# A change to a kernel

A Trainium2 kernel in raw Bass. Each change is traced through the code before it is run; then its result is given, and at the end why.

## The inputs

From the reference program:

~~~python
kernel_name = 'mk_gnn_ffn_d1_gnn_r32_d356f4'
~~~

The reference program's inputs, by name, type and shape:

~~~text
x: float32 [10000, 512]
src: int32 [10000]
dst: int32 [10000]
L0_gnn_W_self: float32 [3, 512, 512]
L0_gnn_W_neigh: float32 [3, 512, 512]
L0_gnn_b: float32 [3, 512]
L0_ffn_Wg: float32 [512, 8]
L0_ffn_W1: float32 [8, 512, 64]
L0_ffn_b1: float32 [8, 64]
L0_ffn_W2: float32 [8, 64, 512]
L0_ffn_b2: float32 [8, 512]
L0_ffn_ln_g: float32 [512]
L0_ffn_ln_b: float32 [512]
L0_ffn_out_g: float32 [512]
L0_ffn_out_b: float32 [512]
~~~

## The kernel

This version passes the check below. Parts that the changes do not touch are left out, as marked.

~~~python
from contextlib import ExitStack
import concourse.bass as bass
from concourse import mybir
ALU = mybir.AluOpType
ACT = mybir.ActivationFunctionType
AX = mybir.AxisListType
F32 = mybir.dt.float32
F16 = mybir.dt.float16
BF16 = mybir.dt.bfloat16
I32 = mybir.dt.int32
U32 = mybir.dt.uint32
P = 128
N = 10000
E = 10000
D = 512
KC = D // P
LAYERS = 3
# ... lines 18 to 20 left out
T = -(-E // EPT)
# ... lines 22 to 48 left out
GROUP = 4
# ... lines 50 to 53 left out
class Tile:
# ... lines 55 to 64 left out
    def slot(self, ring):
        return self.t % ring
    @property
    def group(self):
        return self.t // GROUP
    @property
    def place(self):
        return self.t % GROUP
    @property
    def ends_group(self):
        return self.place == GROUP - 1 or self.t == T - 1
    def landed(self, ring):
        before = self.run * ((T + ring - 1 - self.t % ring) // ring)
# ... lines 78 to 83 left out
def run_tiles(tiles, stages, run=0):
    offs = [o for o, _ in stages]
    run_steps(tiles, stages, -max(max(offs), 0), tiles - min(min(offs), 0), run)
# ... lines 87 to 95 left out
def after(eng, sem, n):
    if n > 0:
        eng.wait_ge(sem, n)
# ... lines 99 to 137 left out
        self.tr = sem("turned")
        self.ht = sem("ht")
        self.y = sem("y")
        self.yhi = sem("yhi")
        self.ylo = sem("ylo")
        self.sp = sem("own")
        self.sev = sem("self")
class FfnSems:
    def __init__(self, sem):
        self.out = [sem(f"f3_out{i}") for i in range(2)]
        self.x2 = sem("f3_x2")
        self.bnx = sem("f3_bnx")
        self.aggx = sem("f3_aggx")
        self.ssf = sem("f3_ssf")
        self.lnv = sem("f3_lnv")
        self.pw = sem("f3_pw")
        self.nb = sem("f3_nb")
        self.rest = sem("f3_rest")
        self.xn = sem("f3_xn")
        self.xhi = sem("f3_xhi")
        self.xlo = sem("f3_xlo")
        self.ht = [sem(f"f3_ht{i}") for i in range(HT_RING)]
        self.gate = sem("f3_gate")
        self.logit = sem("f3_logit")
        self.top = sem("f3_top")
        self.topi = sem("f3_topi")
        self.gap = sem("f3_gap")
        self.hot = sem("f3_hot")
        self.th = sem("f3_th")
        self.w48 = sem("f3_w48")
        self.pad = sem("f3_pad")
        self.wt = sem("f3_wt")
        self.wtt = sem("f3_wtt")
        self.up = sem("f3_up")
        self.gel = sem("f3_gel")
        self.spread = sem("f3_spread")
        self.hs = sem("f3_hs")
# ... lines 175 to 182 stand in the diff
        self.prior = [sem(f"f3_prior{i}") for i in range(2)]
        self.o = sem("f3_o")
def build(nc, x, src, dst, W_self, W_neigh, b, Wg, W1, b1, W2, b2, ln_g, ln_b, out_g, out_b, out):
    with ExitStack() as ctx:
        def sb(name, shape, dt=F32):
            return ctx.enter_context(nc.sbuf_tensor(name, shape, dt))
        def ps(name, shape, dt=F32):
            return ctx.enter_context(nc.psum_tensor(name, shape, dt))
        def sem(name):
            return ctx.enter_context(nc.semaphore(name))
        def dram(name, shape, dt):
            return nc.dram_tensor(name, shape, dt)
        Yd = [dram(f"y_rows{l}", [N, 2 * D], F16) for l in range(LAYERS)]
        Sd0 = dram("self_rows0", [N, D], F32)
        Sd = [None] + [dram(f"self_rows{l}", [SLOTS, D], F32) for l in (1, 2)]
        info = dram("node_info", [N, 2], F32)
        table = dram("slot_table", [SLOTS, 2], F32)
        NAMES = ["n0", "s0", "n1", "s1", "n2", "s2", "w1", "w2"]
        WT = {n: sb(f"w_{n}", [P, 2, KC, D], F16) for n in NAMES}
        wg16 = sb("wg16", [P, KC, 2 * EXPERTS], F16)
        b2s = sb("b2s", [P, D], F16)
        spread = sb("spread", [P, D], F16)
        iden_up = sb("iden_up", [P, P], F16)
        raw = sb("raw", [P, 2, KC, D])
        sq = sb("sq", [P, KC, D])
        ups = sb("ups", [P, 16])
        downs = sb("downs", [P, 16])
        nrm = sb("nrm", [P, 16])
        cmax = sb("cmax", [P, 16])
        bias = sb("bias", [P, LAYERS, D])
        b1b = sb("b1b", [P, D])
        ogb = sb("ogb", [P, D])
        obb = sb("obb", [P, D])
        wgr = sb("wgr", [P, KC, EXPERTS])
        wgs = sb("wgs", [P, KC, EXPERTS])
        bgb = sb("bgb", [P, EXPERTS])
        b2r = sb("b2r", [6 * EXPERTS, D])
# ... lines 220 to 227 left out
        bmat = sb("bmat", [P, KC, P])
# ... lines 229 to 264 left out
        SB = [sb(f"SB{i}", [P, D]) for i in range(2)]
# ... lines 266 to 341 left out
        ctx.enter_context(nc.allow_non_contiguous_dma(reason="the layernorm's gain and bias, as columns"))
# ... lines 343 to 345 left out
        f3 = FfnSems(sem)
        XR = [area[:, 16 * D + D * i:16 * D + D * (i + 1)] for i in range(X_RING)]
        def ring(at, n):
            return [area[:, at + D * i:at + D * (i + 1)] for i in range(n)]
        X2 = ring(0, X2_RING)
        XN = ring(16 * D, 2)
        GEL = ring(18 * D, 2)
        Z = ring(20 * D, 2)
        rawf = raw.rearrange("p a c n -> p (a c n)")
        OUT = [rawf[:, D * i:D * (i + 1)] for i in range(2)]
        FH = [rawf[:, D * (2 + i):D * (3 + i)].bitcast(F16).rearrange("p (a n) -> p a n", a=2) for i in range(2)]
        HS = [rawf[:, D * (4 + i):D * (5 + i)] for i in range(2)]
        HTR = []
        for name in ("n0", "s0"):
            flat = WT[name].rearrange("p a c n -> p (a c n)")
            HTR += [flat[:, 2 * D * i:2 * D * (i + 1)].rearrange("p (a c n) -> p a c n", a=2, c=KC) for i in range(4)]
        late = WT["n1"].rearrange("p a c n -> p (a c n)").bitcast(F32)
        late_at = [0]
        def lt(n, dt=F32, parts=P):
            at = late_at[0]
            late_at[0] = at + n
            v = late[0:parts, at:at + n]
            return v if dt is F32 else v.bitcast(dt)
        mvb = lt(4 * GROUP).rearrange("p (i t two) -> p i t two", i=2, two=2)
        vvb = lt(4 * GROUP).rearrange("p (i t two) -> p i t two", i=2, two=2)
        pwb = lt(4 * GROUP).rearrange("p (i t two) -> p i t two", i=2, two=2)
        nbb = lt(2 * GROUP).rearrange("p (i t) -> p i t", i=2)
        r2b = lt(4 * GROUP).rearrange("p (i t) -> p i t", i=4)
        ezb = lt(4 * GROUP).rearrange("p (i t) -> p i t", i=4)
        lgb = lt(2 * GROUP * EXPERTS).rearrange("p (i t e) -> p i t e", i=2, t=GROUP)
        gvb = lt(2 * GROUP * 8).rearrange("p (i t e) -> p i t e", i=2, t=GROUP)
        gib = lt(2 * GROUP * 8, U32).rearrange("p (i t e) -> p i t e", i=2, t=GROUP)
        gapb = lt(2 * GROUP).rearrange("p (i t) -> p i t", i=2)
        thb = lt(2 * GROUP).rearrange("p (i t) -> p i t", i=2)
        hotb = lt(4 * GROUP * EXPERTS).rearrange("p (i t k e) -> p i t k e", i=2, t=GROUP, k=2)
        prb = lt(2 * GROUP).rearrange("p (t k) -> p t k", k=2)
        phb = lt(GROUP, F16).rearrange("p (t k) -> p t k", k=2)
        plb = lt(2 * GROUP).rearrange("p (t k) -> p t k", k=2)
        W128 = lt(GROUP * P, F16).rearrange("p (i t n) -> p i t n", i=2, t=GROUP)
# ... lines 385 to 392 stand in the diff
        psW = psY[1]
        psO = psS
        def products(eng, acc, lhs, w, stop=True):
            n = 0
            for c in range(KC):
                for a, bpart in ((0, 0), (0, 1), (1, 0)):
                    mm = eng.matmul(acc, lhs[:, a, c, :], w[:, bpart, c, :], start=(n == 0),
                                    stop=(stop and n == 3 * KC - 1))
                    n += 1
            return mm
        @block.sync
        def _(sp):
            def load_weight(m):
                name = NAMES[m]
                if m >= 2:
                    sp.wait_ge(s_wlo, m - 1)
                    sp.wait_ge(s_whi, m - 1)
                to = raw[:, m % 2, :, :]
                if name == "w1":
                    for c in range(KC):
                        sp.dma_start(to[:, c, :].rearrange("p (e h) -> p e h", e=EXPERTS),
                                     W1[:, c * P:(c + 1) * P, :].rearrange("e p h -> p e h")).then_inc(s_wload[m % 2], 16)
                elif name == "w2":
                    w2f = W2.rearrange("e h d -> (e h) d")
                    for c in range(KC):
                        sp.dma_start(to[:, c, :], w2f[c * P:(c + 1) * P, :]).then_inc(s_wload[m % 2], 16)
                else:
                    w, l = M_OF[name]
                    for c in range(KC):
                        sp.dma_start(to[:, c, :], w[l, c * P:(c + 1) * P, :]).then_inc(s_wload[m % 2], 16)
            def small_loads():
                sp.dma_start(bcol[:, :], ln_b.rearrange("(c p) -> p c", p=P)).then_inc(s_bload, 16)
                sp.dma_start(gcol[:, :], ln_g.rearrange("(c p) -> p c", p=P)).then_inc(s_bload, 16)
                for l in range(LAYERS):
                    sp.dma_start(bias[:, l, :], b[l, :].partition_broadcast(P)).then_inc(s_bload, 16)
                sp.dma_start(b1b[:, :], b1.rearrange("e h -> (e h)").partition_broadcast(P)).then_inc(s_bload, 16)
                sp.dma_start(ogb[:, :], out_g.partition_broadcast(P)).then_inc(s_bload, 16)
                sp.dma_start(obb[:, :], out_b.partition_broadcast(P)).then_inc(s_bload, 16)
# ... lines 431 to 451 left out
            def store(t):
# ... lines 453 to 457 left out
                sp.dma_start(Sd0[bass.ds(t.t * P, rows), :], SB[t.slot(2)][0:rows, :]).then_inc(s.s2[t.slot(2)], 16)
# ... lines 459 to 461 left out
            for l in (1, 2):
# ... lines 463 to 470 left out
                def store_self(t, s=s, l=l):
                    sp.wait_ge(s.sev, (t + 1).n)
                    sp.dma_start(Sd[l][bass.ds(t.t * P, P), :], SB[t.slot(2)][:, :]).then_inc(s.s2[t.slot(2)], 16)
                if l == 1:
                    run_tiles(T, [(0, store_self)])
                else:
# ... lines 477 to 480 left out
                    run_tiles(T, [(0, store_self), (5, load_self), (2, out_bias)], 1)
# ... lines 482 to 487 left out
            def turn_x(t):
                t = t.own
                i, q = t.slot(2), t.slot(HT_RING)
                sp.wait_ge(f3.xhi, (t + 1).n)
                sp.wait_ge(f3.xlo, (t + 1).n)
                after(sp, f3.down, (t + (1 - HT_RING)).n)
# ... lines 494 to 496 left out
            run_tiles(T, [(6, load_self3), (-1, turn_x)], 2)
        @block.gpsimd
        def _(pool):
# ... lines 500 to 573 left out
            for l in (1, 2, 3):
# ... lines 575 to 581 left out
                def gather(t, s=s, l=l):
# ... lines 583 to 587 left out
                def by_node(t, s=s, l=l):
# ... lines 589 to 594 left out
                    to, frm = (Sl[i], Sd0) if l == 1 else (X[i], x)
                    pool.indirect_dma_start(to[:, :], None, frm[:, :],
                                            bass.IndirectOffsetOnAxis(ap=pinT[:, t.t:t.t + 1], axis=0),
                                            bounds_check=node_limit, oob_is_err=False
                                            ).then_inc((s.x if l == 1 else s.xg)[i], 16)
                def norm(t, s=s, l=l):
                    i = t.slot(2)
                    pool.wait_ge(s.ss, (t + 1).n)
                    after(pool, s.hlo, (t + -1).n)
                    pool.tensor_tensor(scl[:, i:i + 1], ssm[:, i:i + 1], halfpow[:, 1:2], ALU.pow).then_inc(s.sc, 1)
                def put_y(t, s=s, l=l):
                    i = t.slot(2)
                    pool.wait_ge(s.yhi, (t + 1).n)
                    pool.wait_ge(s.ylo, (t + 1).n)
                    pool.indirect_dma_start(Yd[l][:, :], bass.IndirectOffsetOnAxis(ap=poutT[:, t.t:t.t + 1], axis=0),
                                            YB[i][:, :], None, bounds_check=node_limit, oob_is_err=False
                                            ).then_inc(s.ys[i], 16)
                if l < 3:
                    st = [(6, gather), (0, put_y), (3, norm)]
                    if l == 1:
                        st.append((5, by_node))
                    run_tiles(T, st, l - 1)
            s = ph[3]
            def pow_of_group(t):
                t = t.own
                if not t.ends_group:
                    return
                g, k = t.group, t.place + 1
                i = g % 2
                pool.wait_ge(f3.lnv, g + 1)
                after(pool, f3.nb, g - 1)
                after(pool, f3.xn, GROUP * (g - 1))
                pool.tensor_tensor(pwb[:, i, 0:k, :], vvb[:, i, 0:k, :], powers[:, 0:k, :], ALU.pow).then_inc(f3.pw, 1)
            def norm3(t):
                i = t.slot(2)
                o = t.own
                pool.wait_ge(s.dv2, (t + 1).n)
                after(pool, f3.x2, (o + -1).n)
# ... lines 633 to 645 stand in the diff
                t = t.own
                i = t.slot(2)
                pool.wait_ge(f3.o, (t + 1).n)
                if t.t == 0:
                    for k in range(2):
                        pool.wait_ge(f3.prior[k], 16 * ((TN + 1 - k) // 2))
# ... lines 652 to 659 stand in the diff
        def _(act):
            act.wait_ge(s_const, 1)
            act.activation(junk[:, 0:P], ones[:, :], ACT.Square).then_inc(s_warm, 1)
            act.wait_ge(s_warm, 1)
            def squares(m):
                name = NAMES[m]
                act.wait_ge(s_wload[m % 2], 64 * (m // 2 + 1))
                if name == "w1":
                    act.wait_ge(s_wgain, 1)
                after(act, s_cn, m)
                act.activation(sqw, raw[:, m % 2, :, :], ACT.Square).then_inc(s_sq, 1)
                if name == "w2":
                    act.wait_ge(s_bload, 16 * 15)
                    act.activation(sqb2[:, :], b2r[0:EXPERTS, :], ACT.Square).then_inc(s_sqb, 1)
            def weight_hi(m):
                act.wait_ge(s_scale, m + 1)
                act.activation(WT[NAMES[m]][:, 0, :, :], raw[:, m % 2, :, :], ACT.Copy, scale=ups[:, m:m + 1]
                               ).then_inc(s_whi, 1)
            def gate_squares():
                act.wait_ge(s_wgain, 2)
                act.wait_ge(s_cn, 8)
                act.activation(sqw[:, 0, 0:KC * EXPERTS].rearrange("p (c e) -> p c e", c=KC), wgs[:, :, :], ACT.Square
                               ).then_inc(s_sq, 1)
            for m in range(N_FIRST):
                squares(m)
            s = ph[0]
            def hi0(t):
                i = t.slot(2)
                act.wait_ge(s.rr, (t + 1).n)
                after(act, s.tr, (t + -1).n)
                act.activation(HH[i][:, 0, :], R[i][:, :], ACT.Copy, scale=LN_UP).then_inc(s.hhi, 1)
            def yhi(t, l):
                i = t.slot(2)
                s = ph[l]
                act.wait_ge(s.y, (t + 1).n)
                if t.t >= 2:
                    act.wait_ge(s.ys[i], (t + -2).landed(2))
                k = Y_LN / (WUP * LN_UP) if l == 0 else Y_H / (WUP * H_UP)
                act.activation(YB[i][:, 0:D], psY[i][:, :], ACT.Copy, scale=k).then_inc(s.yhi, 1)
            def turn0(t):
# ... lines 700 to 702 left out
                act.activation(HT[i][:, :, :, :], psT[i][:, :, :, :], ACT.Copy).then_inc(s.ht, 1)
# ... lines 704 to 707 left out
            def carry_hi(t, l):
# ... lines 709 to 715 left out
                act.activation(G[o][0:1, 0:D], psA[0 if l == 3 else i][0:1, :], ACT.Copy, scale=1.0 / CARRY
# ... lines 717 to 726 left out
            def hhi(t, l):
# ... lines 728 to 732 left out
                act.activation(HH[i][:, 0, :], RR[i][:, :], ACT.Copy, scale=scl[:, i:i + 1]).then_inc(s.hhi, 1)
            def first_carry(l):
                act.wait_ge(ph[l].g[0], Tile(0, l - 1).landed(GRING))
                act.activation(G[0][0:1, :], G[0][0:1, :], ACT.Copy, scale=0.0).then_inc(ph[l].c0, 1)
            for l in (1, 2):
                first_carry(l)
                run_tiles(T, [(2, lambda t, l=l: hhi(t, l)), (0, lambda t, l=l: yhi(t, l)),
                                      (3, lambda t, l=l: carry_hi(t, l)), (3, lambda t, l=l: relu(t, l))], l - 1)
            first_carry(3)
            def carry_rest_in(t):
# ... lines 743 to 746 left out
                act.activation(G[o][0:1, D:2 * D], psA[0][0:1, :], ACT.Copy, scale=1.0 / CARRY
                               ).then_inc(ph[3].clo, 1)
            def sum_squares3(t):
                i = t.slot(2)
                act.wait_ge(ph[3].rr, (t + 1).n)
                after(act, f3.ssf, (t.own + -1).n)
                act.activation(junk[:, :], RR[i][:, :], ACT.Square, accum_out=ss[:, i:i + 1]).then_inc(ph[3].dv2, 1)
            def xn(t):
                t = t.own
                i, g = t.slot(2), t.group % 2
                act.wait_ge(f3.nb, t.group + 1)
                after(act, f3.xlo, (t + -1).n)
                act.activation(XN[i], X2[t.slot(X2_RING)], ACT.Identity, bias=nbb[:, g, t.place:t.place + 1],
                               scale=pwb[:, g, t.place, 0:1]).then_inc(f3.xn, 1)
            def xhi(t):
                t = t.own
                i = t.slot(2)
                act.wait_ge(f3.xn, (t + 1).n)
                if t.t >= 2:
                    act.wait_ge(f3.ht[(t + -2).slot(HT_RING)], (t + -2).landed(HT_RING))
                act.activation(HH[i][:, 0, :], XN[i], ACT.Copy).then_inc(f3.xhi, 1)
            def gate_tanh(t):
                t = t.own
                if not t.ends_group:
                    return
                g, k = t.group, t.place + 1
                act.wait_ge(f3.gap, g + 1)
                after(act, f3.w48, g - 1)
                act.activation(thb[:, g % 2, 0:k], gapb[:, g % 2, 0:k], ACT.Tanh, scale=0.5).then_inc(f3.th, 1)
            def weights_in(t):
                t = t.own
                i = t.slot(4)
                act.wait_ge(f3.wt, (t + 1).n)
                after(act, f3.down, (t + -3).n)
                act.activation(WTT[i][:, :], psWT[:, 0:P], ACT.Copy).then_inc(f3.wtt, 1)
            def gelu(t):
                t = t.own
                i = t.slot(2)
                act.wait_ge(f3.up, (t + 1).n)
# ... lines 786 to 791 stand in the diff
                act.wait_ge(f3.hs, (t + 1).n)
# ... lines 793 to 800 stand in the diff
            def link(ins):
                n[0] += 1
                ins.then_inc(s_dv, 1)
                dve.wait_ge(s_dv, n[0])
            dve.memset(eDi, -1).then_inc(s_epad, 1)
            dve.memset(eNi, -1).then_inc(s_epad, 1)
            dve.memset(eSi, 0).then_inc(s_epad, 1)
            dve.memset(zero, 0.0).then_inc(s_infoz, 1)
            link(dve.memset(tinit[:, :, 0:1], BIG))
            dve.memset(tinit[:, :, 1:2], 1.0).then_inc(s_infoz, 1)
            dve.wait_ge(s_const, 2)
            link(dve.tensor_copy(iden16[:, :], iden[:, :]))
            link(dve.tensor_copy(iota_row[:, :], iota_i[:, 0:P]))
            link(dve.tensor_copy(iota16[:, :], iota_i[:, 0:P]))
            link(dve.tensor_copy(ones16[:, :], ones[:, :]))
            link(dve.tensor_copy(iota127[:, :], iota_i[:, P:2 * P]))
            link(dve.tensor_copy(edge_no[:, :], iota_i[:, 2 * P:2 * P + EPT]))
            link(dve.tensor_copy(tile128[:, :], iota_i[:, 3 * P - 1:3 * P]))
            dve.tensor_copy(node_no[:, :], node_no_i[:, :]).then_inc(s_constv, 1)
            def scales(c, k):
                dve.wait_ge(s_nrm, k)
                if c == C["w1"]:
                    link(dve.tensor_reduce(small[:, 2:3], b1b[:, :], AX.X, ALU.max, apply_absolute_value=True))
                    link(dve.tensor_scalar(nrm[:, c:c + 1], small[:, 2:3], 1.0 / 32, nrm[:, c:c + 1], ALU.mult, ALU.max))
                bits = nrm[:, c:c + 1].bitcast(U32)
                link(dve.tensor_scalar(expo[:, :], bits, 0x7F800000, None, ALU.bitwise_and))
                link(dve.tensor_scalar(downs[:, c:c + 1], expo[:, :].bitcast(F32), 0.5 / WUP, None, ALU.mult))
                link(dve.tensor_scalar(ups[:, c:c + 1].bitcast(U32), expo[:, :], 0x7F800000, None, ALU.bitwise_xor))
                return dve.tensor_scalar(ups[:, c:c + 1], ups[:, c:c + 1], WUP, W2_MOST if c == C["w2"] else None,
                                         ALU.mult, *([ALU.min] if c == C["w2"] else []))
            dve.wait_ge(s_eload, 96)
            r1 = slice(0, EPT)
            link(dve.tensor_copy(eD[:, r1], eDi))
            link(dve.tensor_copy(eN[:, r1], eNi))
            link(dve.tensor_copy(eSRC[:, 1:P], eSi))
            link(dve.memset(eSRC[:, 0:1], 0.0))
            link(dve.tensor_tensor(eL[:, r1], eD[:, r1], eN[:, r1], ALU.not_equal))
            link(dve.tensor_tensor_scan(eCS[:, r1], ones[0:T, r1], eL[:, r1], 0.0, ALU.mult, ALU.add))
            link(dve.tensor_copy(stot, eCS[:, EPT - 1:EPT]))
            link(dve.tensor_tensor(eEX[:, r1], eCS[:, r1], eL[:, r1], ALU.subtract))
            link(dve.tensor_scalar(eT1[:, r1], eEX[:, r1], stot, None, ALU.is_lt))
            link(dve.scalar_tensor_tensor(eCOL[:, 1:P], eEX[:, r1], 1.0, eT1[:, r1], ALU.add, ALU.mult))
# ... lines 843 to 853 left out
            def edges():
# ... lines 855 to 857 left out
                link(dve.tensor_tensor(eDEG[:, 1:P], edge_no[0:T, :], eT1[:, r1], ALU.subtract))
                link(dve.memset(eDEG[:, 0:1], 1.0))
                link(dve.tensor_scalar(eSLOT[:, :], eCOL[:, :], tile128[0:T, 0:1], None, ALU.add))
                link(dve.scalar_tensor_tensor(eDST[:, 1:P], eD[:, r1], -BIG, eL[:, r1], ALU.add, ALU.mult))
                link(dve.memset(eDST[:, 0:1], 0.0))
                dve.tensor_scalar(eDST[:, :], eDST[:, :], BIG, None, ALU.add).then_inc(s_tab, 1)
# ... lines 864 to 872 left out
            def bias_columns():
                dve.wait_ge(s_bload, 16 * 15)
                for c in range(KC):
                    link(dve.tensor_scalar(bmat[:, c, :], ones[:, :], bcol[:, c:c + 1], None, ALU.mult))
# ... lines 877 to 883 left out
            def weight_lo(m):
# ... lines 885 to 887 left out
                dve.scalar_tensor_tensor(parts[:, 1, :, :].rearrange("p c n -> p (c n)"),
                                         raw[:, m % 2, :, :].rearrange("p c n -> p (c n)"), ups[:, m:m + 1],
                                         parts[:, 0, :, :].rearrange("p c n -> p (c n)"),
                                         ALU.mult, ALU.subtract).then_inc(s_wlo, 1)
            def gain():
# ... lines 893 to 896 left out
                link(dve.tensor_tensor(b1b[:, :], psA[1][:, :], b1b[:, :], ALU.add))
# ... lines 898 to 909 left out
            def gate_parts():
                link(scales(CG, 9))
                link(dve.tensor_scalar(wg16[:, :, 0:EXPERTS], wgs[:, :, :], ups[:, CG:CG + 1], None, ALU.mult))
                link(dve.scalar_tensor_tensor(wg16[:, :, EXPERTS:2 * EXPERTS], wgs[:, :, :], ups[:, CG:CG + 1],
                                              wg16[:, :, 0:EXPERTS], ALU.mult, ALU.subtract))
                c1 = C["w1"]
                link(dve.tensor_scalar(small[:, 3:4], nrm[:, c1:c1 + 1], ROOT_D, small[:, 2:3], ALU.mult, ALU.add))
# ... lines 917 to 921 left out
            def bias1_parts():
# ... lines 923 to 929 left out
                link(dve.tensor_tensor(sq[0:2, 1, :], sq[0:2, 0, :], b1h, ALU.subtract))
                link(dve.tensor_scalar(sq[0:2, 2, :], b1h, iden[0:2, 0:1], None, ALU.mult))
                link(dve.scalar_tensor_tensor(b1s[0:2, :], sq[0:2, 1, :], iden[0:2, 1:2], sq[0:2, 2, :], ALU.mult, ALU.add))
# ... lines 933 to 946 left out
            def bias2_parts():
# ... lines 948 to 962 left out
                link(dve.scalar_tensor_tensor(lo48, b2r[:, :], ups[0:rows, at], b2h, ALU.mult, ALU.subtract))
                link(dve.tensor_scalar(hi48, b2h, rowmask[:, 0:1], None, ALU.mult))
                link(dve.tensor_scalar(small[0:rows, 4:5], rowmask[:, 0:1], -1.0, 1.0, ALU.mult, ALU.add))
                link(dve.scalar_tensor_tensor(b2s[0:rows, :], lo48, small[0:rows, 4:5], hi48, ALU.mult, ALU.add))
# ... lines 967 to 973 left out
            def stats0(t):
# ... lines 975 to 977 left out
                dve.bn_stats(st6[:, :], XR[i]).then_inc(s.r, 1)
                dve.wait_ge(s.r, (t + 1).n)
                after(dve, s.rr, (t + (1 - X_RING)).n)
                dve.bn_aggr(mv[:, i, :], st6[:, :]).then_inc(s.dv, 1)
                dve.wait_ge(s.dv, (t + 1).n)
                after(dve, s.sc, (t + (1 - X_RING)).n)
                dve.tensor_scalar(ssm[:, i:i + 1], mv[:, i, 1:2], LN_EPS, None, ALU.add).then_inc(s.ss, 1)
            def norm0(t):
# ... lines 986 to 989 left out
                dve.tensor_scalar(R[i][:, :], XR[q], mv[:, q, 0:1], scl[:, q:q + 1], ALU.subtract, ALU.mult
                                  ).then_inc(s.rr, 1)
            def lo0(t):
# ... lines 993 to 995 left out
                dve.scalar_tensor_tensor(HH[i][:, 1, :], R[i][:, :], LN_UP, HH[i][:, 0, :], ALU.mult, ALU.subtract
# ... lines 997 to 1003 left out
            def ylo(t, l):
# ... lines 1005 to 1008 left out
                dve.scalar_tensor_tensor(YB[i][:, D:2 * D], psY[i][:, :], k, YB[i][:, 0:D], ALU.mult, ALU.subtract
                                         ).then_inc(s.ylo, 1)
            def sev(t, l):
# ... lines 1012 to 1017 left out
                dve.scalar_tensor_tensor(SB[i][:, :], psS[i][:, :], downs[:, c:c + 1], bias[:, l, :],
                                         ALU.mult, ALU.add).then_inc(s.sev, 1)
            def unplaced_nodes():
# ... lines 1021 to 1025 left out
                link(dve.tensor_tensor_scan(nCZ, ones[0:NP_, 0:NF], nZ, 0.0, ALU.mult, ALU.add))
                dve.tensor_copy(small[0:NP_, 5:6], nCZ[:, NF - 1:NF]).then_inc(s_tab, 1)
            def node_ranks():
                dve.wait_ge(s_tabp, 4)
                link(dve.tensor_copy(small[0:NP_, 6:7], psA[1][0:NP_, 0:1]))
                link(dve.tensor_scalar(S1, psA[1][0:NP_, 1:1 + T], 1.0, None, ALU.add))
                link(dve.tensor_tensor(Fj, iota127[0:NP_, 0:T], psA[1][0:NP_, 1 + T:1 + 2 * T], ALU.subtract))
                link(dve.tensor_tensor(nR, nCZ, nZ, ALU.subtract))
                link(dve.tensor_scalar(nR, nR, small[0:NP_, 6:7], None, ALU.add))
            def free_slots(t):
                at = (t + -STEP_SLOTS).t * NODES_A_STEP
                for k in range(at, min(at + NODES_A_STEP, NF)):
                    c = k - at
                    dve.scalar_tensor_tensor(junk[0:NP_, c * T:(c + 1) * T] if c < 6 else free_junk, Fj, nR[:, k:k + 1], S1,
                                             ALU.is_le, ALU.mult, accum_out=nSL[:, k:k + 1]).then_inc(s_free, 1)
            def slots_by_node():
                dve.wait_ge(s_free, NF)
                link(dve.tensor_tensor(nSL, nSL, nR, ALU.add))
                link(dve.tensor_tensor(nSL, nSL, nZ, ALU.mult))
                link(dve.tensor_tensor(nSL, nSL, nI[:, :, 0], ALU.add))
# ... lines 1046 to 1091 left out
            def carry_lo(t, l):
# ... lines 1093 to 1097 left out
                dve.scalar_tensor_tensor(G[o][0:1, D:2 * D], psA[0 if l == 3 else i][0:1, :], 1.0 / CARRY,
                                         G[o][0:1, 0:D], ALU.mult, ALU.subtract).then_inc(s.clo, 1)
            def combine(t, l):
# ... lines 1101 to 1110 left out
                dve.scalar_tensor_tensor(R[i][:, :], psA[0 if l == 3 else i][:, :], invs[:, l - 1, t.t:t.t + 1],
                                         Sl[i][:, :], ALU.mult, ALU.add).then_inc(s.r, 1)
            def sum_squares(t, l):
# ... lines 1114 to 1116 left out
                dve.scalar_tensor_tensor(junk[:, :], R[i][:, :], 0.0, R[i][:, :], ALU.max, ALU.mult,
                                         accum_out=ss[:, i:i + 1]).then_inc(s.dv2, 1)
# ... lines 1119 to 1125 left out
            def hlo(t, l):
# ... lines 1127 to 1129 left out
                dve.scalar_tensor_tensor(HH[i][:, 1, :], RR[i][:, :], scl[:, i:i + 1], HH[i][:, 0, :],
                                         ALU.mult, ALU.subtract).then_inc(s.hlo, 1)
            for l in (1, 2):
                run_tiles(T, [(5, lambda t, l=l: one_hot(t, l)), (1, lambda t, l=l: turn(t, l)),
# ... lines 1134 to 1138 left out
            def x2(t):
# ... lines 1140 to 1145 left out
                dve.scalar_tensor_tensor(X2[q], RR[i][:, :], scl[:, i:i + 1], X[i][:, :], ALU.mult, ALU.add
                                         ).then_inc(f3.x2, 1)
            def x2_stats(t):
                t = t.own
                dve.wait_ge(f3.x2, (t + 1).n)
                dve.bn_stats(st6[:, :], X2[t.slot(X2_RING)]).then_inc(f3.bnx, 1)
            def x2_mean_var(t):
                t = t.own
                dve.wait_ge(f3.bnx, (t + 1).n)
                dve.bn_aggr(mvb[:, t.group % 2, t.place, :], st6[:, :]).then_inc(f3.aggx, 1)
            def group_vars(t):
# ... lines 1157 to 1159 left out
                g, k = t.group, t.place + 1
# ... lines 1161 to 1163 left out
                dve.tensor_scalar(vvb[:, i, 0:k, 0], mvb[:, i, 0:k, 1], (1.0 + LN_EPS) / LN_UP ** 2, (LN_EPS / LN_UP) ** 2,
                                  ALU.mult, ALU.add)
                dve.tensor_scalar(vvb[:, i, 0:k, 1], mvb[:, i, 0:k, 1], LN_EPS, None, ALU.add).then_inc(f3.lnv, 1)
            def group_scales(t):
# ... lines 1168 to 1170 left out
                g, k = t.group, t.place + 1
                i, q = g % 2, g % 4
                dve.wait_ge(f3.pw, g + 1)
                after(dve, f3.xn, GROUP * (g - 1))
                after(dve, f3.zv, GROUP * (g - 3))
                link(dve.scalar_tensor_tensor(r2b[:, q, 0:k], pwb[:, i, 0:k, 1], 0.5 * CONF_UP / LN_UP, pwb[:, i, 0:k, 0],
                                              ALU.mult, ALU.mult))
                dve.scalar_tensor_tensor(ezb[:, q, 0:k], r2b[:, q, 0:k], downs[:, FINAL:FINAL + 1], r2b[:, q, 0:k],
# ... lines 1179 to 1181 left out
            def xlo(t):
                t = t.own
                i = t.slot(2)
                dve.wait_ge(f3.xhi, (t + 1).n)
                dve.tensor_tensor(HH[i][:, 1, :], XN[i], HH[i][:, 0, :], ALU.subtract).then_inc(f3.xlo, 1)
            def logits(t):
                t = t.own
                dve.wait_ge(f3.gate, (t + 1).n)
                dve.scalar_tensor_tensor(lgb[:, t.group % 2, t.place, :], psG[:, 0:EXPERTS], downs[:, CG:CG + 1], bgb[:, :],
                                         ALU.mult, ALU.add).then_inc(f3.logit, 1)
            def largest(t):
                t = t.own
                i, j = t.group % 2, t.place
                dve.wait_ge(f3.logit, (t + 1).n)
                dve.max(gvb[:, i, j, :], lgb[:, i, j, :]).then_inc(f3.top, 1)
            def largest_index(t):
                t = t.own
                i, j = t.group % 2, t.place
                dve.wait_ge(f3.top, (t + 1).n)
                dve.max_index(gib[:, i, j, :], gvb[:, i, j, :], lgb[:, i, j, :]).then_inc(f3.topi, 1)
            def gaps(t):
# ... lines 1203 to 1205 left out
                g, k = t.group, t.place + 1
# ... lines 1207 to 1209 left out
                dve.tensor_tensor(gapb[:, i, 0:k], gvb[:, i, 0:k, 0], gvb[:, i, 0:k, 1], ALU.subtract).then_inc(f3.gap, 1)
            def hots(t):
                t = t.own
                if not t.ends_group:
                    return
                g, k = t.group, t.place + 1
                i = g % 2
                dve.wait_ge(f3.topi, (t + 1).n)
                dve.tensor_tensor(hotb[:, i, 0:k, :, :],
                                  iota_row[:, 0:EXPERTS].unsqueeze(1).unsqueeze(1).to_broadcast([P, k, 2, EXPERTS]),
                                  gib[:, i, 0:k, 0:2].unsqueeze(3).to_broadcast([P, k, 2, EXPERTS]), ALU.is_equal
                                  ).then_inc(f3.hot, 1)
            def confidences(t):
                t = t.own
                if not t.ends_group:
                    return
                g, k = t.group, t.place + 1
                i, q = g % 2, g % 4
                dve.wait_ge(f3.th, g + 1)
                link(dve.scalar_tensor_tensor(prb[:, 0:k, 0], thb[:, i, 0:k], 1.0, r2b[:, q, 0:k], ALU.add, ALU.mult))
                link(dve.scalar_tensor_tensor(prb[:, 0:k, 1], r2b[:, q, 0:k], 2.0, prb[:, 0:k, 0], ALU.mult, ALU.subtract))
                link(dve.tensor_copy(phb[:, 0:k, :], prb[:, 0:k, :]))
                link(dve.tensor_tensor(plb[:, 0:k, :], prb[:, 0:k, :], phb[:, 0:k, :], ALU.subtract))
                dve.wait_ge(f3.hot, g + 1)
                after(dve, f3.wt, GROUP * (g - 1))
                for j in range(3):
                    part = plb if j == 2 else prb
                    w = dve.tensor_tensor(W128[:, i, 0:k, 2 * EXPERTS * j:2 * EXPERTS * (j + 1)].rearrange(
                        "p t (k e) -> p t k e", k=2), hotb[:, i, 0:k, :, :],
                                          part[:, 0:k, :].unsqueeze(3).to_broadcast([P, k, 2, EXPERTS]), ALU.mult)
                w.then_inc(f3.w48, 1)
            def hs(t):
                t = t.own
                i = t.slot(2)
                dve.wait_ge(f3.gel, (t + 1).n)
                dve.wait_ge(f3.spread, (t + 1).n)
                dve.scalar_tensor_tensor(HS[i], GEL[i], downs[:, CB:CB + 1], psW[:, :], ALU.mult, ALU.mult
                                         ).then_inc(f3.hs, 1)
            def flo(t):
                t = t.own
# ... lines 1250 to 1269 stand in the diff
                i = t.slot(2)
                dve.wait_ge(f3.o1, (t + 1).n)
                dve.wait_ge(f3.zr, (t + 1).n)
                if t.t >= 2:
                    dve.wait_ge(f3.out[i], (t + -2).landed(2))
                dve.scalar_tensor_tensor(OUT[i], Z[i], zr[:, i:i + 1], X2[t.slot(X2_RING)], ALU.mult, ALU.add
                                         ).then_inc(f3.o, 1)
# ... lines 1277 to 1283 stand in the diff
            pe.wait_ge(s_constv, 1)
            def tp(o, i, rows):
                return pe.transpose(o, i, iden[0:rows, 0:rows])
            def bias_products():
                m = C["w1"]
                pe.wait_ge(s_bm, 1)
                pe.wait_ge(s_wload[m % 2], 64 * (m // 2 + 1))
                for c in range(KC):
                    mm = pe.matmul(psA[1][:, :], bmat[:, c, :], raw[:, m % 2, c, :], start=(c == 0), stop=(c == KC - 1))
                mm.then_inc(s_ffb, 1)
                pe.wait_ge(s_cmax, m)
                for c in range(KC):
                    mm = pe.matmul(psA[0][:, 0:EXPERTS], bmat[:, c, :], wgr[:, c, :], start=(c == 0), stop=(c == KC - 1))
                mm.then_inc(s_ffb, 1)
            def square_sums(m):
                name = NAMES[m]
                pe.wait_ge(s_sq, m + 1)
                after(pe, s_cmax, m)
                for c in range(KC):
                    mm = pe.matmul(psA[0][:, :], ones16[:, :], sqw[:, c, :], start=(c == 0),
                                   stop=(c == KC - 1 and name != "w2"))
                if name == "w2":
                    pe.wait_ge(s_sqb, 1)
                    mm = pe.matmul(psA[0][:, :], ones16[0:EXPERTS, :], sqb2[:, :], start=False, stop=True)
                mm.then_inc(s_cn, 1)
            def gate_sums():
                pe.wait_ge(s_sq, 9)
                pe.wait_ge(s_cmax, 8)
                for c in range(KC):
                    mm = pe.matmul(psA[0][:, 0:EXPERTS], ones16[:, :], sqw[:, 0, EXPERTS * c:EXPERTS * (c + 1)], start=(c == 0),
                                   stop=(c == KC - 1))
                mm.then_inc(s_cn, 1)
            def counts_before():
                pe.wait_ge(s_tab, 4)
                pe.wait_ge(s_wgain, 1)
                pe.matmul(psA[1][0:NP_, 0:1], upper[0:NP_, 0:NP_], small[0:NP_, 5:6], start=True, stop=True)
                pe.matmul(psA[1][0:NP_, 1:1 + 2 * T], smat, iu, start=True, stop=True).then_inc(s_tabp, 1)
            def turn_nodes():
# ... lines 1322 to 1387 left out
            for l in (1, 2):
                run_tiles(T, [(0, lambda t, l=l: neigh(t, l)), (1, lambda t, l=l: turn(t, l)),
                                     (0, lambda t, l=l: own(t, l)), (3, lambda t, l=l: aggregate(t, l))], l - 1)
            def gate(t):
                t = t.own
                pe.wait_ge(f3.ht[t.slot(HT_RING)], t.landed(HT_RING))
                after(pe, f3.logit, t.t)
                products(pe, psG[:, 0:EXPERTS], HTR[t.slot(HT_RING)], wg16.rearrange("p c (a e) -> p a c e", a=2)
                         ).then_inc(f3.gate, 1)
            def turn_w(t):
                t = t.own
                pe.wait_ge(f3.w48, t.group + 1)
                after(pe, f3.wtt, t.t)
                pe.wait_ge(f3.pad, 1)
                pe.transpose(psWT[:, 0:P], W128[:, t.group % 2, t.place, :], iden16[:, :]).then_inc(f3.wt, 1)
            def up(t):
                t = t.own
                h = HTR[t.slot(HT_RING)]
                w = WT["w1"]
                after(pe, f3.gel, t.t)
                for m in range(KC):
                    cols = slice(m * P, (m + 1) * P)
                    first = True
                    for c in range(KC):
                        for a, bpart in ((0, 0), (1, 0), (0, 1)):
                            pe.matmul(psH[:, cols], w[:, bpart, c, cols], h[:, a, c, :], start=first, stop=False)
                            first = False
                    mm = pe.matmul(psH[:, cols], b1s[:, cols], c2row[:, :], start=False, stop=True)
                mm.then_inc(f3.up, 1)
            def spread_w(t):
                t = t.own
                pe.wait_ge(f3.wtt, (t + 1).n)
                after(pe, f3.hs, t.t)
                for m in range(KC):
                    mm = pe.matmul(psW[:, m * P:(m + 1) * P], spread[:, m * P:(m + 1) * P], WTT[t.slot(4)][:, :],
                                   start=True, stop=True)
                mm.then_inc(f3.spread, 1)
            def down(t):
                t = t.own
                i = t.slot(2)
                h = HTR[t.slot(HT_RING)]
# ... lines 1429 to 1434 stand in the diff
                        pe.matmul(psO[i][:, c * P:(c + 1) * P], h[:, a, c, :], iden_up[:, :], start=False, stop=False)
                pe.matmul(psO[i][:, :], WTT[t.slot(4)][:, :], b2s[:, :], start=False, stop=True).then_inc(f3.down, 1)
            def carry_rest(t):
                if t.t == T - 1:
                    return
                o = (t + 1).slot(GRING)
                pe.wait_ge(s.r, (t + 1).n)
                pe.wait_ge(s.chi, (t + 1).n - t.run)
                pe.matmul(psA[0][:, :], minus[:, :], G[o][:, 0:D], start=False, stop=True,
                          skip_group_check=True).then_inc(f3.rest, 1)
            s = ph[3]
            run_tiles(T, [(4, lambda t: aggregate(t, 3)), (-9, down), (4, carry_rest), (-7, turn_w),
                          (-7, up), (-7, spread_w), (-2, gate)], 2)
_INS = ['x', 'src', 'dst', 'L0_gnn_W_self', 'L0_gnn_W_neigh', 'L0_gnn_b', 'L0_ffn_Wg', 'L0_ffn_W1', 'L0_ffn_b1',
        'L0_ffn_W2', 'L0_ffn_b2', 'L0_ffn_ln_g', 'L0_ffn_ln_b', 'L0_ffn_out_g', 'L0_ffn_out_b']
_OUTS = [((N, D), 'float32')]
def kernel(**inputs):
    import numpy as _np
    import concourse.bacc as _bacc
    from concourse import mybir as _mybir
    from concourse.bass_utils import run_bass_kernel_spmd as _run
    nc = _bacc.Bacc("TRN2", target_bir_lowering=False, num_devices=1)
    arrays, args = {}, []
    for name in _INS:
        a = _np.ascontiguousarray(inputs[name])
        arrays[f"in_{name}_dram"] = a
        args.append(nc.dram_tensor(f"in_{name}_dram", a.shape, _mybir.dt.from_np(a.dtype), kind="ExternalInput").ap())
    for i, (shape, dtype) in enumerate(_OUTS):
        dt = _mybir.dt.from_np(_np.dtype(dtype))
        args.append(nc.dram_tensor(f"out_{i}_dram", shape, dt, kind="ExternalOutput").ap())
    build(nc, *args)
    r = _run(nc, [arrays], core_ids=[0])
    return r.results[0]["out_0_dram"]
~~~

## The check

Each version is built for the chip and then run in the instruction-level simulator with its race detector on. The run must end, and the outputs must be finite and agree with the reference within bounds. A version can fail by a data race, a semaphore race, a deadlock, NaN or inf, wrong values, a read of memory that it has not written, or a refusal by the build. The simulator fills memory that was never written with NaN and refuses most reads of bytes that still belong to an earlier tile. The race detector takes semaphore waits and drains, with what follows from them, as order. Queue order serves between TensorE's matmuls and transposes, except in the row-tile case below; on another engine it does not order a compute instruction's write after an earlier compute instruction's read, whatever the distance. It also counts as data races, when nothing orders them, two engines on one PSUM bank and 32-partition quadrant, reads included; two matmuls from different row tiles of one tiling mode into one bank and quadrant; and two Pool instructions in which different Q7 cores both read or both write the same 16 partitions, the cores being counted from each operand's start partition. A wait on an engine's compute instruction covers its earlier compute instructions. Most reads of SBUF or PSUM bytes last written under another tensor's name are refused, padding included.

## Change 1, to the kernel above

~~~diff
--- before.py
+++ after.py
@@ -175,8 +175,9 @@
         self.fhi = sem("f3_fhi")
         self.flo = sem("f3_flo")
         self.down = sem("f3_down")
-        self.bnz = sem("f3_bnz")
-        self.aggz = sem("f3_aggz")
+        self.zsum = sem("f3_zsum")
+        self.zmean = sem("f3_zmean")
+        self.zdev = sem("f3_zdev")
         self.zv = sem("f3_zv")
         self.zr = sem("f3_zr")
         self.o1 = sem("f3_o1")
@@ -385,8 +386,10 @@
         WTT = [lt(P // 2, F16) for i in range(4)]
         zr = sb("zr", [P, 2])
         zv = sb("zv", [P, 2])
-        zm = sb("zm", [P, 2, 2])
-        st6b = sb("st6b", [P, 6])
+        sumz = sb("sumz", [P, 2])
+        zneg = sb("zneg", [P, 2])
+        ssz = sb("ssz", [P, 2])
+        z_junk = [bmat.rearrange("p c n -> p (c n)"), SB[0][:, :]]
         psWT = psT[1].rearrange("p a c n -> p (a c n)")
         psG = psA[1]
         psH = psY[0]
@@ -633,13 +636,20 @@
                 pool.tensor_scalar(ssm[:, i:i + 1], ss[:, i:i + 1], 1e-24, None, ALU.max).then_inc(f3.ssf, 1)
                 pool.wait_ge(f3.ssf, o.t + 1)
                 pool.tensor_tensor(scl[:, i:i + 1], ssm[:, i:i + 1], halfpow[:, 1:2], ALU.pow).then_inc(s.sc, 1)
+            def z_mean(t):
+                t = t.own
+                i = t.slot(2)
+                pool.wait_ge(f3.zsum, (t + 1).n)
+                after(pool, f3.zdev, (t + -1).n)
+                after(pool, f3.o1, (t + -1).n)
+                pool.tensor_scalar(zneg[:, i:i + 1], sumz[:, i:i + 1], -1.0 / D, None, ALU.mult).then_inc(f3.zmean, 1)
             def zr_of(t):
                 t = t.own
                 i = t.slot(2)
-                pool.wait_ge(f3.aggz, (t + 1).n)
+                pool.wait_ge(f3.zdev, (t + 1).n)
                 after(pool, f3.o, (t + -1).n)
-                pool.tensor_scalar(zv[:, i:i + 1], zm[:, i, 1:2], ezb[:, t.group % 4, t.place:t.place + 1], None, ALU.add
-                                   ).then_inc(f3.zv, 1)
+                pool.tensor_scalar(zv[:, i:i + 1], ssz[:, i:i + 1], 1.0 / D, ezb[:, t.group % 4, t.place:t.place + 1],
+                                   ALU.mult, ALU.add).then_inc(f3.zv, 1)
                 pool.wait_ge(f3.zv, (t + 1).n)
                 pool.tensor_tensor(zr[:, i:i + 1], zv[:, i:i + 1], halfpow[:, 1:2], ALU.pow).then_inc(f3.zr, 1)
             def put_out(t):
@@ -652,8 +662,8 @@
                 pool.indirect_dma_start(out[:, :], bass.IndirectOffsetOnAxis(ap=poutT[:, t.t:t.t + 1], axis=0),
                                         OUT[i], None, bounds_check=node_limit, oob_is_err=False, compute_op=ALU.add
                                         ).then_inc(f3.out[i], 16)
-            run_tiles(T, [(7, gather), (5, by_node), (4, norm3), (3, pow_of_group), (-9, zr_of),
-                          (-10, put_out)], 2)
+            run_tiles(T, [(7, gather), (5, by_node), (4, norm3), (3, pow_of_group), (-10, zr_of),
+                          (-9, z_mean), (-11, put_out)], 2)
             for i in range(2):
                 pool.wait_ge(f3.out[i], 16 * ((T + 1 - i) // 2))
         @block.scalar
@@ -786,6 +796,19 @@
                 after(act, f3.hs, (t + -1).n)
                 c = C["w1"]
                 act.activation(GEL[i], psH[:, :], ACT.Gelu_apprx_tanh, scale=downs[:, c:c + 1]).then_inc(f3.gel, 1)
+            def z_sum(t):
+                t = t.own
+                i = t.slot(2)
+                act.wait_ge(f3.down, (t + 1).n)
+                after(act, f3.zmean, (t + -1).n)
+                act.activation(z_junk[0], psO[i][:, :], ACT.Copy, accum_out=sumz[:, i:i + 1]).then_inc(f3.zsum, 1)
+            def z_deviations(t):
+                t = t.own
+                i = t.slot(2)
+                act.wait_ge(f3.zmean, (t + 1).n)
+                after(act, f3.zv, (t + -1).n)
+                act.activation(z_junk[1], psO[i][:, :], ACT.Square, bias=zneg[:, i:i + 1], accum_out=ssz[:, i:i + 1]
+                               ).then_inc(f3.zdev, 1)
             def fhi(t):
                 t = t.own
                 i = t.slot(2)
@@ -793,8 +816,8 @@
                 after(act, f3.down, (t + -1).n)
                 act.activation(FH[i][:, 0, :], HS[i], ACT.Copy).then_inc(f3.fhi, 1)
             run_tiles(T, [(4, lambda t: carry_hi(t, 3)), (-8, fhi), (4, lambda t: relu(t, 3)),
-                          (4, sum_squares3), (4, carry_rest_in), (-7, weights_in), (-1, xn), (-1, xhi),
-                          (-3, gate_tanh), (-7, gelu)], 2)
+                          (4, sum_squares3), (4, carry_rest_in), (-10, z_deviations), (-7, weights_in), (-1, xn),
+                          (-1, xhi), (-3, gate_tanh), (-7, gelu), (-9, z_sum)], 2)
         @block.vector
         def _(dve):
             n = [0]
@@ -1250,20 +1273,11 @@
                 i = t.slot(2)
                 dve.wait_ge(f3.fhi, (t + 1).n)
                 dve.tensor_tensor(FH[i][:, 1, :], HS[i], FH[i][:, 0, :], ALU.subtract).then_inc(f3.flo, 1)
-            def z_stats(t):
-                t = t.own
-                dve.wait_ge(f3.down, (t + 1).n)
-                dve.bn_stats(st6b[:, :], psO[t.slot(2)][:, :]).then_inc(f3.bnz, 1)
-            def z_mean_var(t):
-                t = t.own
-                dve.wait_ge(f3.bnz, (t + 1).n)
-                after(dve, f3.zv, (t + -1).n)
-                dve.bn_aggr(zm[:, t.slot(2), :], st6b[:, :]).then_inc(f3.aggz, 1)
             def z_gain(t):
                 t = t.own
                 i = t.slot(2)
-                dve.wait_ge(f3.aggz, (t + 1).n)
-                dve.scalar_tensor_tensor(Z[i], psO[i][:, :], zm[:, i, 0:1], ogb[:, :], ALU.subtract, ALU.mult
+                dve.wait_ge(f3.zmean, (t + 1).n)
+                dve.scalar_tensor_tensor(Z[i], psO[i][:, :], zneg[:, i:i + 1], ogb[:, :], ALU.add, ALU.mult
                                          ).then_inc(f3.o1, 1)
             def result(t):
                 t = t.own
@@ -1277,7 +1291,7 @@
             run_tiles(T, [(-8, hs), (3, x2), (2, group_scales), (-4, confidences), (3, x2_stats),
                           (4, lambda t: combine(t, 3)), (-3, logits), (-8, flo), (-3, largest), (3, x2_mean_var),
                           (-3, largest_index), (6, lambda t: one_hot(t, 3)), (-3, gaps), (3, group_vars),
-                          (-9, z_stats), (-3, hots), (-9, z_mean_var), (-10, result), (-9, z_gain), (-1, xlo)], 2)
+                          (-3, hots), (-11, result), (-10, z_gain), (-1, xlo)], 2)
         @block.tensor
         def _(pe):
             pe.wait_ge(s_const, 1)
@@ -1429,6 +1443,7 @@
                 pe.wait_ge(f3.fhi, (t + 1).n)
                 pe.wait_ge(f3.flo, (t + 1).n)
                 after(pe, f3.o1, (t + -1).n)
+                after(pe, f3.zdev, (t + -1).n)
                 products(pe, psO[i][:, :], FH[i].rearrange("p a (c n) -> p a c n", c=KC), WT["w2"], stop=False)
                 for a in range(2):
                     for c in range(KC):
~~~

### Trace

Step 1. The hunks in order.
- Sems: `bnz`, `aggz` go; `zsum`, `zmean`, `zdev` come.
- Buffers: `zm`, `st6b` go; `sumz`, `zneg`, `ssz` ([P, 2]) come; `z_junk` aliases `bmat` and `SB[0]`.
- Pool: new `z_mean` at -9; `zr_of` moves to -10 and reads `ssz`; `put_out` moves to -11.
- ACT: new `z_sum` at -9 (last in the list) and `z_deviations` at -10 (after `carry_rest_in`); both read `psO[i]`.
- DVE: `z_stats`, `z_mean_var` go; `z_gain` waits on `zmean` and adds `zneg`; offsets `result` -11, `z_gain` -10.
- PE: `down` gains a wait on `zdev`.

Step 2. Counting convention. Waits of the form `(t + 1).n` ask that tile t is done, so `(t + -1).n` asks for tile t-2. With rings of 2 this is the previous user of slot i. `run_tiles` gives each stage tile k+o in step k, in list order, as the printed offsets imply; the body of `run_steps` is left out.

Step 3. Names and removed waits. `bnz` and `aggz` were waited on in `z_mean_var`, `z_gain` and `zr_of`; the first is removed, the other two now use `zmean` and `zdev`. No printed wait on an old name remains. The three [P, 2] buffers and two fewer small ones change space by a few bytes.

Step 4. Values. `sumz` is the row sum from `ACT.Copy` with `accum_out`; `zneg` is -sum/512. `ACT.Square` with bias `zneg` gives (z - mean)^2, and its sum goes to `ssz`. `zr_of` computes `ssz` * 1/D + `ezb`, which is variance plus the scaled epsilon, as before. `z_gain` takes z + `zneg`, times `ogb`. The algebra is right. ScalarE and VectorE may read PSUM, and Pool touches only SBUF here, so the operands are legal.

Step 5. Is `zneg` overwritten too soon? `z_mean` of tile 2 (i = 0) waits `after(pool, f3.zdev, 1)` and `after(pool, f3.o1, 1)`: tile 0's two readers are done. `sumz` column 0 is rewritten by `z_sum` of tile 2 after `after(act, f3.zmean, 1)`. `ssz` column 0 is rewritten after `after(act, f3.zv, 1)`, when Pool has read it. All three are held.

Step 6. Deadlock? PE step k runs `down`(k-9), then `carry_rest`(k+4). ACT step k runs `carry_rest_in`(k+4) before `z_deviations`(k-10), and it plausibly waits on `f3.rest`. If `down`(k-9) needed `zdev` of k-10, PE and ACT would block each other. By step 2 it waits for count k-10, so for tile k-11, which ACT did in step k-1. No cycle there. Pool step k: `zr_of`(k-10) needs `zdev`(k-10), ACT step k, which needs `zmean`(k-10), Pool step k-1. `z_mean`(k-9) needs `zsum`(k-9), ACT step k, which needs `down`(k-9), PE step k. `result`(k-11) needs `zr`(k-11), Pool step k-1. Each chain goes back in steps.

Step 7. Are PSUM readers of `psO[i]` separated? `psO = psS`, and `psO[i][:, :]` is [P, 512] fp32, one whole 2 KiB bank over all four quadrants. Take tile 0. `z_sum` waits on `down` and reads bank 0; Pool waits `zsum` and increments `zmean`. Then two engines wait for the very same event:
- ACT: `act.wait_ge(f3.zmean, (t + 1).n)`, then `Square` on `psO[0]`.
- DVE: `dve.wait_ge(f3.zmean, (t + 1).n)`, then `scalar_tensor_tensor` on `psO[0]`.
Both start after `zmean` >= 1. `z_deviations` does not wait on `o1`, and `z_gain` does not wait on `zdev`. The question is whether some other chain orders them.

Step 8. Chain from ACT to DVE. `z_deviations`(k-10) is in ACT step k. What does DVE wait for before `z_gain`(k-10) in step k? `hs`(k-8) waits `gel`(k-8), ACT step k-1, and `spread`(k-8), PE step k-1. `flo`(k-8) waits `fhi`(k-8), which stands before `z_deviations` in ACT step k. `confidences` waits `th` of a `gate_tanh` at -3 against its own -4, so step k-1 or earlier. `result`(k-11) waits `zr`(k-11), hence `zdev`(k-11), one tile short. `combine`(k+4) has left-out waits, but its producer `aggregate`(k+4) comes first in PE step k, and the ACT stages at +4 stand before `z_deviations`. Nothing printed gives DVE the completion of `z_deviations`(k-10).

Step 9. Chain from DVE to ACT. Before `z_deviations`(k-10), ACT step k waits on `hs`(k-8) and, through `relu` and `carry_rest_in`, at most on `combine`(k+4) of DVE step k; both are issued before `z_gain`, which is next to last in its list. `after(act, f3.zv, ...)` covers tile k-12. `zmean`(k-10) needs `o1` of k-12 only. So `z_gain`(k-10) is not ordered before it either. The two reads can coincide in every tile: in the first (bank 0), in a middle one such as tile 41 (bank 1), and in the last.

Step 10. Is read against read a fault? The Trainium skill's page "PSUM — Partial Sum Buffer" says that two engines on one bank and quadrant at once raise `PSUM_COLLISION`, ScalarE-read with VectorE-read included, and the check states that it counts reads. The old code had both readers of `psO` on DVE, so the case did not arise.

Step 11. Other pairs on the bank. `z_sum`(t) against `z_gain`(t): ordered by `zsum` then `zmean`. `down`(t) against tile t-2's readers: ordered by `o1` and the new `zdev` wait, and `down` completes before `z_sum`. `z_gain`(t) writes `Z[i]`, read by `result`(t-2): between them `result`(t-1) waits `o1` of `z_gain`(t-1), issued after `result`(t-2), so that is covered.

Step 12. Junk aliases. `z_junk[0]` takes over `bmat`, whose printed reader is `bias_products`; the layers' work lies between. `z_junk[1]` is `SB[0]`, read by the `store_self` DMAs; `load_self3` and by implication layer 3's `combine` come after these landed, though lines 482 to 487 are left out. Both are only written afterwards, by ACT, so no stale read arises.

Step 13. Weighing. Values, slots, names and step order hold. The one fault is steps 7 to 10: `z_deviations` and `z_gain` of the same tile read the same PSUM bank from ACT and DVE, released by the same `zmean` increment, with nothing between. It recurs for every tile and does not depend on left-out lines as far as the printed order shows. The forecast is a data race report, a PSUM bank conflict.

Verdict before the run: it fails with a data race (chance of passing: 4 in 100).

### Result

The version failed with a data race.

~~~text
PsumBankConflict: PSUM bank conflict (core 0): DVE READ(psS0) and the earlier Activation READ(psS0) both use PSUM bank 6, partitions 0-31, and nothing orders them: the earlier instruction is Activation instruction #979 and engine DVE is only synchronized with Activation instructions through #975.
Prior Instruction I-8304 : ACT Activation wait:S[f3_zmean]>=1 out=[dt.float32@SB0_set:[[512, 128], [1, 512]], dt.float32@ssz_set:[[2, 128], [1, 1]]] in=[dt.float32@psS0_set:[[512, 128], [1, 512]], dt.float32@zneg_set:[[2, 128], [1, 1]], 1, 0] func=ActivationFunctionType.Square  update:S[f3_zdev]++1
Current Instruction I-16764 : DVE TensorScalarPtr wait:S[f3_zmean]>=1 out=[dt.float32@area_set+10240:[[12288, 128], [1, 512]]] in=[dt.float32@psS0_set:[[512, 128], [1, 512]], dt.float32@zneg_set:[[2, 128], [1, 1]], dt.float32@ogb_set:[[512, 128], [1, 512]]] op0=AluOpType.add reverse0=False op1=AluOpType.mult reverse1=False apply_transpose=False is_tensor_scalar_addr=False is_scalar_tensor_tensor=True is_tensor_tensor_scan=False negate_second_output=False  update:S[f3_o1]++1
~~~

## Trying a fix

Step 7 found it. `zmean`>=1 makes this tile 0: `z_deviations` (Activation #979) and `z_gain` both read psS0, bank 6, while DVE is synchronized with Activation only through #975. `z_gain` must wait on `zdev`, whose increment also follows `zmean`.

~~~diff
--- before.py
+++ after.py
@@ -1277,5 +1277,5 @@
                 t = t.own
                 i = t.slot(2)
-                dve.wait_ge(f3.zmean, (t + 1).n)
+                dve.wait_ge(f3.zdev, (t + 1).n)
                 dve.scalar_tensor_tensor(Z[i], psO[i][:, :], zneg[:, i:i + 1], ogb[:, :], ALU.add, ALU.mult
                                          ).then_inc(f3.o1, 1)
~~~

`zdev` of tile t closes both reads on ACT, and `zneg` stays ordered through the wait on `zmean` there. The new edge joins DVE step k to ACT step k; the printed ACT stages before `z_deviations` need only DVE stages ahead of `z_gain`, so no cycle shows. The risk is in what the fault hid: `result` one step later against the unprinted X2_RING, likely 16, and the reuse of `SB[0]`. Chance of passing: 84 in 100.

The patched version passed the check.

The pass confirms that waiting on `zdev` orders the two reads in the simulator; no chip ran it. It cures the fault and gives up the overlap of one tile's `z_gain` and `z_deviations`. "must wait on `zdev`" is too strong: a wait for `o1` in `z_deviations` would also order them, but was not run. X2_RING and the `SB[0]` reuse rested on left-out lines.

## Why change 1 failed

The rule, that two engines on one bank and quadrant conflict even when both read, comes from the check and from the Trainium skill's page "PSUM — Partial Sum Buffer". Before the change `bn_stats` and `z_gain` read `psO[i]` from DVE alone. A chip would be harmed if the reads overlap: that page measures mostly wrong data for colliding readers. This kernel on a chip: not run.

The trace in hindsight. The forecast was right. Step 7 decided it, by seeing both readers released by the same increment; steps 8 and 9 looked for an ordering chain either way and found none printed. The message shows the pair for tile 0; conflicts in later tiles are likely, not shown.

Steps 7 and 9 say "bank 0" and "bank 1" for `psO[0]` and `psO[1]`. Those are slot numbers: the message places `psS0` in PSUM bank 6. The argument needs only that both reads are of the same bank.

Step 6's "Each chain goes back in steps" is false for the links it lists from `z_mean`(k-9): `zsum`(k-9) and `down`(k-9) are both in step k. That chain goes back only one link further, where `down`(k-9) waits for `fhi`(k-9) and `flo`(k-9) of step k-1. The conclusion of no deadlock is not affected.

Steps 6, 8, 9 and 12 rested partly on left-out lines. The patched version's pass supports the step order of 6 and the junk aliases of 12 in the simulator.

To carry over. When a change moves some reads of a PSUM bank to another engine, check that every pair of readers on different engines that share a 32-partition quadrant of the bank is ordered, by a semaphore wait, a drain or what follows from them, and not only each reader against the writer; two waits on one increment order nothing between them.
